# A change to a kernel

A Trainium2 kernel in raw Bass. Each change is traced through the code before it is run; then its result is given, and at the end why.

## The inputs

From the reference program:

~~~python
kernel_name = 'mk_adj_resnorm_d1_adj_r2_607cfe'
_drawn_inputs = setup_inputs
def setup_inputs(seed: int=0):
    np.random.seed(seed)
    _w = jnp.asarray
    def _rec_inputs():
        import jax
        import jax.numpy as jnp
        _gk = jax.random.key(seed)
        x = -0.0002928 + 1 * jax.random.normal(jax.random.fold_in(_gk, 1), (16, 512, 256), jnp.float32)
        _a = jax.random.bernoulli(jax.random.fold_in(_gk, 2), 0.0078125, (16, 512, 512))
        _a = jnp.logical_or(_a, jnp.eye(512, dtype=bool))
        adj = _a.astype(jnp.int32)
        return (x, adj)
    x, adj = _rec_inputs()
    def _L0_gnn_setup():
        import jax, jax.numpy as jnp
        import numpy as np
        B, N, D = (8, 512, 256)
        NH = 8
        DK = D // NH
        key = jax.random.key(seed)
        ks = jax.random.split(key, 6)
        x = jax.random.normal(ks[0], (B, N, D), dtype=jnp.float32)
        adj = jax.random.randint(ks[1], (B, N, N), 0, 2, dtype=jnp.int32)
        adj = jnp.maximum(adj, jnp.eye(N, dtype=jnp.int32)[None])
        s = 1.0 / np.sqrt(D)
        Wq = jax.random.normal(ks[2], (D, D), dtype=jnp.float32) * s
        Wk = jax.random.normal(ks[3], (D, D), dtype=jnp.float32) * s
        Wv = jax.random.normal(ks[4], (D, D), dtype=jnp.float32) * s
        Wo = jax.random.normal(ks[5], (D, D), dtype=jnp.float32) * s
        return {'x': x, 'adj': adj, 'Wq': Wq, 'Wk': Wk, 'Wv': Wv, 'Wo': Wo}
    _L0_gnn_all = _L0_gnn_setup()
    _L0_gnn_in = {k: v for k, v in _L0_gnn_all.items() if k in ('Wq', 'Wk', 'Wv', 'Wo')}
    del _L0_gnn_all
    return {'x': x, 'adj': adj, 'L0_gnn_Wq': _L0_gnn_in['Wq'], 'L0_gnn_Wk': _L0_gnn_in['Wk'], 'L0_gnn_Wv': _L0_gnn_in['Wv'], 'L0_gnn_Wo': _L0_gnn_in['Wo']}
def setup_inputs(seed=0):
    import zlib
    import numpy as np
    out = dict(_drawn_inputs(seed))
    spreads = {}
    factors = {}
    for name, (base, spread) in spreads.items():
        noise = np.random.default_rng([zlib.crc32(name.encode()), seed]).standard_normal(out[name].shape)
        drawn = base * np.exp(spread * noise) if base else spread * noise
        out[name] = jnp.asarray(drawn.astype(out[name].dtype))
    for name, factor in factors.items():
        out[name] = (out[name] * factor).astype(out[name].dtype)
    return out
~~~

## The kernel

This version passes the check below.

~~~python
from contextlib import ExitStack
import concourse.bass as bass
from concourse import mybir
F32 = mybir.dt.float32
F32R = mybir.dt.float32r
BF16 = mybir.dt.bfloat16
I32 = mybir.dt.int32
ALU = mybir.AluOpType
ACT = mybir.ActivationFunctionType
B, N, D, H = 16, 512, 256, 8
DK = D // H
P = 128
NT = N // P
KT = D // P
HG = P // DK
G = H // HG
TILES = H * NT
ROWS = 3 * DK
SCALE = 1.0 / float(DK) ** 0.5
MASKED = -1.0e30
EPS = 1e-5
PACKS = 6 * 16
SEEDED = (0, 1, 2, 3)
AHEAD = 2
ST_BANKS = 3
FIRST, LAST = -3, B
LOOP_FROM, LOOP_TO = 2, B - 4
class Batch:
    def __init__(self, off, j=None, low=0):
        self.off, self.j, self.low = off, j, low
    def plus(self, n):
        return Batch(self.off + n, self.j, self.low)
    @property
    def parity(self):
        return self.off % 2
    @property
    def exists(self):
        return self.j is not None or 0 <= self.off < B
    def count(self, per_batch, k):
        if self.j is None:
            return self.off * per_batch + k
        assert 2 * self.low * per_batch + self.off * per_batch + k > 0
        return self.j * (2 * per_batch) + (self.off * per_batch + k)
    def count_of_parity(self, per_batch, k):
        if self.j is None:
            return (self.off // 2) * per_batch + k
        assert (self.low + self.off // 2) * per_batch + k > 0
        return self.j * per_batch + ((self.off // 2) * per_batch + k)
    @property
    def index(self):
        return self.off if self.j is None else self.j * 2 + self.off
def wait(eng, sem, value):
    if not isinstance(value, int) or value > 0:
        eng.wait_ge(sem, value)
def wait_apart(eng, sem, value, passed):
    if not isinstance(value, int) or value > 0:
        eng.wait_ge(sem, value).then_inc(passed, 1)
def run_periods(eng, period):
    for b in range(FIRST, LOOP_FROM):
        period(Batch(b))
    with eng.Fori(LOOP_FROM // 2, LOOP_TO // 2) as j:
        for off in range(2):
            period(Batch(off, j, LOOP_FROM // 2))
    for b in range(LOOP_TO, LAST + 1):
        period(Batch(b))
EXTRA = [
    ("x_t", 0, 0, 2), ("x_t", 1, 0, 2), ("mask_t", 0, 0, 1), ("max_t", 1, 0, 0),
    ("pv", 1, 0, -1), ("den", 1, 0, -1), ("pv", 1, 1, -1), ("pv", 1, 2, -1),
    ("pv", 1, 3, -1), ("qk", 0, 0, 2), ("qk", 0, 1, 2), ("mask_t", 1, 0, 1),
    ("qk", 1, 0, 2), ("qk", 1, 1, 2), ("v", 0, 0, 1), ("v", 0, 1, 1),
    ("out", 0, 0, -1), ("out", 0, 1, -1), ("out", 1, 0, -1), ("out", 1, 1, -1),
    ("pv", 0, 0, 0), ("den", 0, 0, 0), ("pv", 0, 1, 0), ("pv", 0, 2, 0),
    ("pv", 0, 3, 0), ("max_t", 0, 0, 1), ("qk", 2, 0, 2), ("qk", 2, 1, 2),
    ("qk", 3, 0, 2), ("qk", 3, 1, 2), ("v", 1, 0, 1), ("v", 1, 1, 1),
]
SHORT = [(job, part, rel) for job, part, piece, rel in EXTRA if job != "pv" and piece == 0]
SCALAR_EXTRA = {0: ("x_t", 0, 2), 1: ("x_t", 1, 2), 2: ("mask_t", 0, 1), 3: ("max_t", 1, 0),
                10: ("qk", 0, 2), 11: ("mask_t", 1, 1), 13: ("qk", 1, 2), 15: ("v", 0, 1), 25: ("max_t", 0, 1),
                27: ("qk", 2, 2), 29: ("qk", 3, 2), 31: ("v", 1, 1)}
VECTOR_EXTRA = [(2, "mask", 0, 2), (5, "inv", (1, 0), -1), (6, "inv", (1, 1), -1), (6, "inv", (1, 2), -1),
                (7, "inv", (1, 3), -1), (10, "attn", 1, -1), (11, "qk", 0, 2), (14, "qk", 1, 2), (15, "mask", 1, 2),
                (18, "out", 0, -1), (19, "stats", 0, -1), (20, "out", 1, -1), (21, "inv", (0, 0), 0),
                (22, "inv", (0, 1), 0), (22, "inv", (0, 2), 0), (23, "inv", (0, 3), 0), (24, "stats", 1, -1),
                (24, "mean", 0, -1), (26, "attn", 0, 0), (28, "qk", 2, 2), (30, "qk", 3, 2), (31, "rows", 0, -1)]
def graph_attention(nc, x, adj, wq, wk, wv, wo, out):
    with ExitStack() as ctx:
        def sb(name, shape, dt):
            return ctx.enter_context(nc.sbuf_tensor(name, shape, dt))
        def psum(name):
            return ctx.enter_context(nc.psum_tensor(name, [P, 512], F32))
        def sem(name):
            return ctx.enter_context(nc.semaphore(name))
        w_sb = {n: sb(f"w_{n}", [P, KT, D], F32) for n in "qkvo"}
        ident = sb("ident", [P, P], F32)
        ident_bf = sb("ident_bf", [P, P], BF16)
        ones = sb("ones", [P, DK], F32)
        minus_half = sb("minus_half", [P, NT], F32)
        x_in = sb("x_in", [P, NT, D], F32)
        adj_in = sb("adj_in", [P, NT // 2, N], I32)
        y = sb("y", [P, NT, D], F32)
        mask = [sb(f"mask{p}", [P, NT, N], BF16) for p in range(2)]
        mask_t = [sb(f"mask_t{p}", [P, NT, N], BF16) for p in range(2)]
        x_t = [sb(f"x_t{p}", [P, KT, N], F32) for p in range(2)]
        hi = [[sb(f"hi_{n}{g}", [P, N], F32R) for g in range(G)] for n in "qk"]
        lo = [[sb(f"lo_{n}{g}", [P, N], F32R) for g in range(G)] for n in "qk"]
        q_pack = [sb(f"q_pack{p}", [P, H, N], F32R) for p in range(2)]
        k_pack = [sb(f"k_pack{p}", [P, H, N], F32R) for p in range(2)]
        v_sb = [sb(f"v_sb{p}", [P, NT, D], F32) for p in range(2)]
        row_max = [sb(f"row_max{p}", [P, NT, H], F32) for p in range(2)]
        neg_max = sb("neg_max", [HG, N], F32R)
        probs_t = sb("probs_t", [P, H - 1, NT, N], F32)
        probs_sum = sb("probs_sum", [P, HG, N], F32)
        inv_den = sb("inv_den", [P, N], F32)
        attn_t = [sb(f"attn_t{g}", [P, N], F32) for g in range(G)]
        stats = sb("stats", [P, NT, 6], F32)
        mean_var = sb("mean_var", [P, NT, 2], F32)
        var_eps = sb("var_eps", [P, NT], F32)
        rstd = sb("rstd", [P, NT], F32)
        ps_s = [psum(f"ps_s{i}") for i in range(2)]
        ps_st = [psum(f"ps_st{i}") for i in range(ST_BANKS)]
        ps_pv = psum("ps_pv")
        ps_short = [psum(f"ps_short{i}") for i in range(2)]
        w_loaded = sem("w_loaded")
        x_loaded = sem("x_loaded")
        adj_loaded = sem("adj_loaded")
        residual_loaded = sem("residual_loaded")
        packs_laid = [[sem(f"packs_laid{p}{g}") for g in range(G)] for p in range(2)]
        max_laid = [[sem(f"max_laid{p}{g}") for g in range(G)] for p in range(2)]
        out_stored = sem("out_stored")
        bits_set = sem("bits_set")
        x_t_ready = sem("x_t_ready")
        qk_ready = sem("qk_ready")
        max_t_ready = sem("max_t_ready")
        mask_t_ready = sem("mask_t_ready")
        v_ready = sem("v_ready")
        out_ready = sem("out_ready")
        scores_ready = sem("scores_ready")
        scores_t_ready = sem("scores_t_ready")
        den_ready = sem("den_ready")
        pv_ready = sem("pv_ready")
        mask_seeded = sem("mask_seeded")
        x_t_copied = sem("x_t_copied")
        hi_copied = sem("hi_copied")
        max_copied = sem("max_copied")
        mask_t_copied = sem("mask_t_copied")
        v_copied = sem("v_copied")
        probs_ready = sem("probs_ready")
        consts_made = sem("consts_made")
        mask_made = sem("mask_made")
        lo_copied = sem("lo_copied")
        max_done = sem("max_done")
        inv_den_made = sem("inv_den_made")
        attn_ready = sem("attn_ready")
        residual_added = sem("residual_added")
        stats_made = sem("stats_made")
        mean_var_made = sem("mean_var_made")
        var_eps_made = sem("var_eps_made")
        normed = sem("normed")
        dve_passed = sem("dve_passed")
        sp_passed = sem("sp_passed")
        zeroed = sem("zeroed")
        idents_made = sem("idents_made")
        partly_summed = sem("partly_summed")
        probs_summed = sem("probs_summed")
        rstd_made = sem("rstd_made")
        def buffer_of(h):
            return h if h < H - 1 else HG - 1
        def bank_before(n):
            return n - ST_BANKS if n >= ST_BANKS else (TILES - 1 - (TILES - 1 - n) % ST_BANKS) - TILES
        x_v = x.rearrange("b (t p) d -> b p t d", p=P)
        adj_v = adj.rearrange("b (t p) m -> b p t m", p=P)
        out_v = out.rearrange("b (t p) d -> b p t d", p=P)
        SHORT_READ = {"x_t": (x_t_copied, 2), "qk": (lo_copied, 4), "max_t": (max_copied, 2),
                      "mask_t": (mask_t_copied, 2), "v": (v_copied, 2), "out": (residual_added, 2),
                      "den": (inv_den_made, 2 * NT)}
        def bank_of(job, part):
            return ps_short[[(j, p) for j, p, _ in SHORT].index((job, part)) % 2]
        def wait_short_bank(eng, b, i):
            while True:
                i -= 2
                if i < 0:
                    b, i = b.plus(-1), i + len(SHORT)
                if b.j is None and b.off < FIRST:
                    return
                job, part, rel = SHORT[i]
                if b.plus(rel).exists:
                    s, per = SHORT_READ[job]
                    each = NT if job == "den" else 1
                    wait(eng, s, b.plus(rel).count(per, each * (part + 1)))
                    return
        block = ctx.enter_context(nc.Block())
        @block.sync
        def _(sp):
            for n, w in zip("qkvo", (wq, wk, wv, wo)):
                sp.dma_start(w_sb[n][:, :, :], w.rearrange("(k p) n -> p k n", p=P)).then_inc(w_loaded, 16)
            def lay_out(b, prev, g):
                wait_apart(sp, lo_copied, b.count(4, 2 * g + 2), sp_passed)
                if prev.exists:
                    wait(sp, scores_t_ready, prev.count(TILES, NT * HG * (g + 1)))
                for pack, srcs in ((q_pack, (hi[0], lo[0], hi[0])), (k_pack, (hi[1], hi[1], lo[1]))):
                    for c, src in enumerate(srcs):
                        sp.dma_start(pack[b.parity][c * DK:(c + 1) * DK, g * HG:(g + 1) * HG, :].bitcast(F32),
                                     src[g][:, :].bitcast(F32)).then_inc(packs_laid[b.parity][g], 16)
            def lay_out_max(b, g):
                wait(sp, max_copied, b.count(2, g + 1))
                sp.dma_start(q_pack[b.parity][ROWS:ROWS + 1, g * HG:(g + 1) * HG, :].bitcast(F32),
                             neg_max[:, :].bitcast(F32)).then_inc(max_laid[b.parity][g], 16)
            def load_adj(b, half):
                wait_apart(sp, mask_made, b.count(2, half), sp_passed)
                sp.dma_start(adj_in[:, :, :], adj_v[b.index, :, 2 * half:2 * half + 2, :]).then_inc(adj_loaded, 16)
            def period(b):
                nx, pk, last = b.plus(3), b.plus(2), b.plus(-1)
                if nx.exists:
                    wait_apart(sp, x_t_ready, nx.count(2, 0), sp_passed)
                    sp.dma_start(x_in[:, :, :], x_v[nx.index]).then_inc(x_loaded, 16)
                if b.exists:
                    lay_out_max(b, 1)
                if last.exists:
                    wait_apart(sp, out_stored, last.count(16, 0), sp_passed)
                    sp.dma_start(y[:, :, :], x_v[last.index]).then_inc(residual_loaded, 16)
                if pk.exists:
                    load_adj(pk, 1)
                    lay_out(pk, b, 0)
                if nx.exists:
                    load_adj(nx, 0)
                if b.plus(1).exists:
                    lay_out_max(b.plus(1), 0)
                if last.exists:
                    wait_apart(sp, normed, last.count(1, 1), sp_passed)
                    sp.dma_start(out_v[last.index], y[:, :, :]).then_inc(out_stored, 16)
                if pk.exists:
                    lay_out(pk, b, 1)
            run_periods(sp, period)
            sp.wait_ge(out_stored, 16 * B)
        @block.tensor
        def _(pe):
            pe.wait_ge(idents_made, 2)
            pe.wait_ge(consts_made, 1)
            pe.wait_ge(w_loaded, 64)
            for bank in ps_st:
                for t in range(NT):
                    mm = pe.matmul(bank[:, t * P:(t + 1) * P], ident_bf[:, :], ident_bf[:, :], start=(t == 0),
                                   stop=(t == NT - 1), skip_group_check=True)
            mm.then_inc(bits_set, 1)
            def scores(b, h, t):
                if h % HG == 0 and t == 0:
                    wait(pe, packs_laid[b.parity][h // HG], b.count_of_parity(PACKS, PACKS))
                wait(pe, max_done, b.count(TILES, NT * h + t - 1))
                pe.matmul(ps_s[t % 2][:, :], q_pack[b.parity][0:ROWS, h, t * P:(t + 1) * P],
                          k_pack[b.parity][0:ROWS, h, :], start=True, stop=True).then_inc(scores_ready, 1)
            def scores_transposed(b, h, t):
                if h % HG == 0 and t == 0:
                    wait(pe, max_laid[b.parity][h // HG], b.count_of_parity(16, 16))
                bank, seeded = ps_st[(NT * h + t) % ST_BANKS], t in SEEDED
                if seeded:
                    pe.wait_ge(mask_seeded, b.count(len(SEEDED) * H, len(SEEDED) * h + SEEDED.index(t) + 1))
                else:
                    if h == 0:
                        pe.wait_ge(mask_t_copied, b.count(2, 2))
                    wait(pe, probs_ready, b.count(TILES, bank_before(NT * h + t) + 1))
                mm = pe.matmul(bank[:, :], k_pack[b.parity][0:ROWS + 1, h, t * P:(t + 1) * P],
                               q_pack[b.parity][0:ROWS + 1, h, :], start=not seeded, stop=seeded, skip_group_check=True)
                if not seeded:
                    mm = pe.matmul(bank[:, :], ident_bf[:, :], mask_t[b.parity][:, t, :], start=False, stop=True,
                                   skip_group_check=True)
                mm.then_inc(scores_t_ready, 1)
            def probs_times_v(b, g, t):
                if t == 0:
                    wait(pe, probs_ready, b.count(TILES, NT * HG * (g + 1)))
                    wait(pe, v_copied, b.count(2, 2))
                    wait(pe, attn_ready, b.count(2, g))
                for i in range(HG):
                    h = g * HG + i
                    mm = pe.matmul(ps_pv[i * DK:(i + 1) * DK, :], v_sb[b.parity][:, t, h * DK:(h + 1) * DK],
                                   probs_t[:, buffer_of(h), t, :], start=(t == 0), stop=(t == NT - 1))
                if t == NT - 1:
                    mm.then_inc(pv_ready, 1)
            def denominators(b, g, _, bank):
                wait(pe, probs_summed, b.count(H, HG * (g + 1)))
                for i in range(HG):
                    mm = pe.matmul(bank[i * DK:(i + 1) * DK, :], ones[:, :], probs_sum[:, i, :],
                                   start=True, stop=True)
                mm.then_inc(den_ready, 1)
            def x_transposed(b, k, _, bank):
                pe.wait_ge(x_loaded, b.count(16, 16))
                for t in range(NT):
                    mm = pe.transpose(bank[:, t * P:(t + 1) * P], x_in[:, t, k * P:(k + 1) * P], ident[:, :])
                mm.then_inc(x_t_ready, 1)
            def project_qk(b, u, k, bank):
                wait(pe, x_t_copied, b.count(2, 2))
                g = u // 2
                mm = pe.matmul(bank[:, :], w_sb["qk"[u % 2]][:, k, g * P:(g + 1) * P], x_t[b.parity][:, k, :],
                               start=(k == 0), stop=(k == KT - 1))
                if k == KT - 1:
                    mm.then_inc(qk_ready, 1)
            def project_v(b, u, i, bank):
                t = 2 * u + i
                for k in range(KT):
                    mm = pe.matmul(bank[:, i * D:(i + 1) * D], x_t[b.parity][:, k, t * P:(t + 1) * P],
                                   w_sb["v"][:, k, :], start=(k == 0), stop=(k == KT - 1))
                if i == 1:
                    mm.then_inc(v_ready, 1)
            def max_transposed(b, g, _, bank):
                wait(pe, max_done, b.count(TILES, NT * HG * (g + 1)))
                for t in range(NT):
                    mm = pe.transpose(bank[0:HG, t * P:(t + 1) * P], row_max[b.parity][:, t, g * HG:(g + 1) * HG],
                                      ident[:, :])
                mm.then_inc(max_t_ready, 1)
            def mask_transposed(b, u, _, bank):
                wait(pe, mask_made, b.count(2, 2))
                half = bank[:, :].bitcast(BF16)
                for mt in (2 * u, 2 * u + 1):
                    for t in range(NT):
                        at = (mt % 2) * N + t * P
                        mm = pe.transpose(half[:, at:at + P], mask[b.parity][:, t, mt * P:(mt + 1) * P], ident_bf[:, :])
                mm.then_inc(mask_t_ready, 1)
            def project_out(b, u, i, bank):
                wait(pe, attn_ready, b.count(2, 2))
                t = 2 * u + i
                for g in range(G):
                    mm = pe.matmul(bank[:, i * D:(i + 1) * D], attn_t[g][:, t * P:(t + 1) * P],
                                   w_sb["o"][:, g, :], start=(g == 0), stop=(g == G - 1))
                if i == 1:
                    mm.then_inc(out_ready, 1)
            jobs = {"x_t": x_transposed, "qk": project_qk, "v": project_v, "max_t": max_transposed,
                    "mask_t": mask_transposed, "out": project_out, "den": denominators}
            def period(b):
                for h in range(H):
                    for t in range(NT):
                        if b.exists:
                            scores_transposed(b, h, t)
                        if b.plus(1).exists:
                            scores(b.plus(1), h, t)
                        job, part, piece, rel = EXTRA[NT * h + t]
                        if b.plus(rel).exists and job == "pv":
                            probs_times_v(b.plus(rel), part, piece)
                        elif b.plus(rel).exists:
                            if piece == 0:
                                wait_short_bank(pe, b, SHORT.index((job, part, rel)))
                            jobs[job](b.plus(rel), part, piece, bank_of(job, part))
            run_periods(pe, period)
        @block.scalar
        def _(act):
            def probs(b, h, t):
                if t == 0 and h in (0, HG - 1, H - 1):
                    wait(act, pv_ready, b.count(2, {0: -1, HG - 1: 0, H - 1: 1}[h]))
                act.wait_ge(scores_t_ready, b.count(TILES, NT * h + t + 1))
                act.activation(probs_t[:, buffer_of(h), t, :], ps_st[(NT * h + t) % ST_BANKS][:, :], ACT.Exp,
                               scale=SCALE).then_inc(probs_ready, 1)
            def seed(b, n):
                if n % NT in SEEDED:
                    if n == 0:
                        act.wait_ge(bits_set, 1)
                        act.wait_ge(mask_t_copied, b.count(2, 2))
                    wait(act, probs_ready, b.count(TILES, bank_before(n) + 1))
                    act.copy(ps_st[n % ST_BANKS][:, :], mask_t[b.parity][:, n % NT, :]).then_inc(mask_seeded, 1)
            def copy_x_t(b, k, bank):
                wait(act, v_ready, b.count(2, -2))
                act.wait_ge(x_t_ready, b.count(2, k + 1))
                act.copy(x_t[b.parity][:, k, :], bank[:, :]).then_inc(x_t_copied, 1)
            def copy_hi(b, u, bank):
                g, prev = u // 2, b.plus(-1)
                wait(act, packs_laid[prev.parity][g], prev.count_of_parity(PACKS, PACKS))
                act.wait_ge(qk_ready, b.count(4, u + 1))
                act.copy(hi[u % 2][g][:, :], bank[:, :]).then_inc(hi_copied, 1)
            def copy_v(b, u, bank):
                wait(act, pv_ready, b.count(2, -2))
                act.wait_ge(v_ready, b.count(2, u + 1))
                act.copy(v_sb[b.parity][:, 2 * u:2 * u + 2, :],
                         bank[:, :].rearrange("p (t d) -> p t d", t=2)).then_inc(v_copied, 1)
            def copy_max(b, g, bank):
                if g == 1:
                    act.wait_ge(max_laid[b.parity][0], b.count_of_parity(16, 16))
                elif b.plus(-1).exists:
                    act.wait_ge(max_laid[b.plus(-1).parity][1], b.plus(-1).count_of_parity(16, 16))
                act.wait_ge(max_t_ready, b.count(2, g + 1))
                act.mul(neg_max[:, :], bank[0:HG, :], -1.0).then_inc(max_copied, 1)
            def copy_mask_t(b, u, bank):
                wait(act, scores_t_ready, b.count(TILES, -TILES))
                act.wait_ge(mask_t_ready, b.count(2, u + 1))
                act.copy(mask_t[b.parity][:, 2 * u:2 * u + 2, :],
                         bank[:, :].bitcast(BF16).rearrange("p (t n) -> p t n", t=2)).then_inc(mask_t_copied, 1)
            jobs = {"x_t": copy_x_t, "qk": copy_hi, "v": copy_v, "max_t": copy_max, "mask_t": copy_mask_t}
            def period(b):
                for h in range(H):
                    for t in range(NT):
                        if b.exists:
                            n = NT * h + t
                            probs(b, h, t)
                            if n + AHEAD < TILES:
                                seed(b, n + AHEAD)
                        if NT * h + t in SCALAR_EXTRA:
                            job, part, rel = SCALAR_EXTRA[NT * h + t]
                            if b.plus(rel).exists:
                                jobs[job](b.plus(rel), part, bank_of(job, part))
                        if b.plus(1).exists and NT * h + t >= TILES - AHEAD:
                            seed(b.plus(1), NT * h + t + AHEAD - TILES)
            run_periods(act, period)
        @block.vector
        def _(dve):
            for p in range(2):
                dve.memset(k_pack[p][ROWS:P, :, :].bitcast(F32), 1.0)
            dve.memset(minus_half[:, :], -0.5)
            dve.memset(ones[:, :], 1.0).then_inc(consts_made, 1)
            def maximum(b, h, t):
                if h == 0 and t == 0:
                    wait(dve, max_t_ready, b.count(2, -2))
                    dve.wait_ge(mask_made, b.count(2, 2))
                wait_apart(dve, scores_ready, b.count(TILES, NT * h + t + 1), dve_passed)
                dve.tensor_tensor_reduce(ps_s[t % 2][:, :], ps_s[t % 2][:, :], mask[b.parity][:, t, :], 1.0, -3.0e38,
                                         ALU.add, ALU.max, row_max[b.parity][:, t, h:h + 1]).then_inc(max_done, 1)
            def make_mask(b, half):
                if half == 0:
                    wait(dve, mask_t_ready, b.count(2, -2))
                dve.wait_ge(adj_loaded, b.count(32, 16 * half + 16))
                dve.tensor_scalar(mask[b.parity][:, 2 * half:2 * half + 2, :], adj_in[:, :, :], 0, MASKED,
                                  ALU.is_equal, ALU.mult).then_inc(mask_made, 1)
            def copy_lo(b, u):
                bank = bank_of("qk", u)
                dve.wait_ge(hi_copied, b.count(4, u + 1))
                dve.tensor_tensor(lo[u % 2][u // 2][:, :], bank[:, :], hi[u % 2][u // 2][:, :].bitcast(F32),
                                  ALU.subtract).then_inc(lo_copied, 1)
            def normalise(b, g):
                dve.wait_ge(pv_ready, b.count(2, g + 1))
                wait(dve, out_ready, b.count(2, 0))
                dve.wait_ge(inv_den_made, b.count(2 * NT, NT * (g + 1)))
                dve.scalar_tensor_tensor(out=attn_t[g][:, :], in0=ps_pv[:, :], scalar=0.0, in1=inv_den[:, :],
                                         op0=ALU.max, op1=ALU.mult).then_inc(attn_ready, 1)
            def invert(b, part):
                g, piece = part
                bank = bank_of("den", g)
                if piece == 0:
                    dve.wait_ge(den_ready, b.count(2, g + 1))
                    wait(dve, attn_ready, b.count(2, g))
                at = slice(piece * P, (piece + 1) * P)
                dve.reciprocal(inv_den[:, at], bank[:, at]).then_inc(inv_den_made, 1)
            def add_residual(b, u):
                dve.wait_ge(residual_loaded, b.count(16, 16))
                dve.wait_ge(out_ready, b.count(2, u + 1))
                rows = y[:, 2 * u:2 * u + 2, :].rearrange("p t d -> p (t d)")
                dve.tensor_tensor(rows, bank_of("out", u)[:, :], rows, ALU.add).then_inc(residual_added, 1)
            def statistics(b, u):
                dve.wait_ge(residual_added, b.count(2, u + 1))
                for t in (2 * u, 2 * u + 1):
                    dve.bn_stats(stats[:, t, :], y[:, t, :]).then_inc(stats_made, 1)
            def mean_and_variance(b, _):
                wait_apart(dve, stats_made, b.count(NT, NT), dve_passed)
                for t in range(NT):
                    ins = dve.bn_aggr(mean_var[:, t, :], stats[:, t, :])
                ins.then_inc(mean_var_made, 1)
                dve.wait_ge(mean_var_made, b.count(1, 1))
                dve.tensor_scalar(var_eps[:, :], mean_var[:, :, 1], EPS, None, ALU.add).then_inc(var_eps_made, 1)
            def normalise_rows(b, _):
                dve.wait_ge(rstd_made, b.count(1, 1))
                for t in range(NT):
                    ins = dve.tensor_scalar(y[:, t, :], y[:, t, :], mean_var[:, t, 0:1],
                                            rstd[:, t:t + 1], ALU.subtract, ALU.mult)
                ins.then_inc(normed, 1)
            jobs = {"mask": make_mask, "inv": invert, "attn": normalise, "qk": copy_lo, "out": add_residual,
                    "stats": statistics, "mean": mean_and_variance, "rows": normalise_rows}
            def period(b):
                for h in range(H):
                    for t in range(NT):
                        if b.plus(1).exists:
                            maximum(b.plus(1), h, t)
                        for after, job, part, rel in VECTOR_EXTRA:
                            if after == NT * h + t and b.plus(rel).exists:
                                jobs[job](b.plus(rel), part)
            run_periods(dve, period)
        @block.gpsimd
        def _(pool):
            for n, idt in enumerate((ident, ident_bf)):
                pool.memset(idt[:, :], 0.0).then_inc(zeroed, 1)
                pool.wait_ge(zeroed, n + 1)
                pool.affine_select(out=idt[:, :], in_=idt[:, :], compare_op=ALU.not_equal, fill=1.0, base=0,
                                   pattern=[[-1, P]], channel_multiplier=1).then_inc(idents_made, 1)
            pool.wait_ge(consts_made, 1)
            def sum_probs(b, h):
                g, i = h // HG, h % HG
                if i == 0:
                    wait(pool, den_ready, b.count(2, g))
                pool.wait_ge(probs_ready, b.count(TILES, NT * (h + 1)))
                total, part = probs_sum[:, i, :], probs_t[:, buffer_of(h), :, :]
                pool.tensor_tensor(total, part[:, 0, :], part[:, 1, :], ALU.add).then_inc(partly_summed, 1)
                pool.wait_ge(partly_summed, b.count(2 * H, 2 * h + 1))
                pool.tensor_tensor(total, total, part[:, 2, :], ALU.add).then_inc(partly_summed, 1)
                pool.wait_ge(partly_summed, b.count(2 * H, 2 * h + 2))
                pool.tensor_tensor(total, total, part[:, 3, :], ALU.add).then_inc(probs_summed, 1)
            def period(b):
                last = b.plus(-1)
                for h in range(H):
                    if b.exists:
                        sum_probs(b, h)
                    if h == 4 and last.exists:
                        pool.wait_ge(var_eps_made, last.count(1, 1))
                        pool.tensor_tensor(rstd[:, :], var_eps[:, :], minus_half[:, :], ALU.pow).then_inc(rstd_made, 1)
            run_periods(pool, period)
def kernel(x, adj, L0_gnn_Wq, L0_gnn_Wk, L0_gnn_Wv, L0_gnn_Wo):
    import numpy as np
    import concourse.bacc as bacc
    from concourse.bass_utils import run_bass_kernel_spmd
    nc = bacc.Bacc("TRN2", target_bir_lowering=False, num_devices=1)
    arrays = {"in_x": x, "in_adj": adj, "in_wq": L0_gnn_Wq, "in_wk": L0_gnn_Wk, "in_wv": L0_gnn_Wv, "in_wo": L0_gnn_Wo}
    for name in ("in_wq", "in_wk"):
        arrays[name] = np.asarray(arrays[name]).reshape(D, G, HG, DK).transpose(0, 1, 3, 2).reshape(D, D)
    arrays = {name: np.ascontiguousarray(a) for name, a in arrays.items()}
    ins = [nc.dram_tensor(name, a.shape, mybir.dt.from_np(a.dtype), kind="ExternalInput").ap()
           for name, a in arrays.items()]
    out = nc.dram_tensor("out", (B, N, D), F32, kind="ExternalOutput").ap()
    graph_attention(nc, *ins, out)
    result = run_bass_kernel_spmd(nc, [arrays], core_ids=[0])
    return result.results[0]["out"]
~~~

## The check

Each version is built for the chip and then run in the instruction-level simulator with its race detector on. The run must end, and the outputs must be finite and agree with the reference within bounds. A version can fail by a data race, a semaphore race, a deadlock, NaN or inf, wrong values, a read of memory that it has not written, or a refusal by the build. The simulator fills memory that was never written with NaN and refuses most reads of bytes that still belong to an earlier tile.

## Change 1, to the kernel above

~~~diff
--- before.py
+++ after.py
@@ -24,6 +24,7 @@
 AHEAD = 2
 ST_BANKS = 3
 FIRST, LAST = -3, B
+LEAD = 12
 LOOP_FROM, LOOP_TO = 2, B - 4
 class Batch:
     def __init__(self, off, j=None, low=0):
@@ -49,6 +50,8 @@
     @property
     def index(self):
         return self.off if self.j is None else self.j * 2 + self.off
+def tile_at(b, n):
+    return b.plus(n // TILES), n % TILES
 def wait(eng, sem, value):
     if not isinstance(value, int) or value > 0:
         eng.wait_ge(sem, value)
@@ -63,25 +66,26 @@
             period(Batch(off, j, LOOP_FROM // 2))
     for b in range(LOOP_TO, LAST + 1):
         period(Batch(b))
+RSTD_AFTER = 8
 EXTRA = [
-    ("x_t", 0, 0, 2), ("x_t", 1, 0, 2), ("mask_t", 0, 0, 1), ("max_t", 1, 0, 0),
-    ("pv", 1, 0, -1), ("den", 1, 0, -1), ("pv", 1, 1, -1), ("pv", 1, 2, -1),
-    ("pv", 1, 3, -1), ("qk", 0, 0, 2), ("qk", 0, 1, 2), ("mask_t", 1, 0, 1),
-    ("qk", 1, 0, 2), ("qk", 1, 1, 2), ("v", 0, 0, 1), ("v", 0, 1, 1),
+    ("x_t", 0, 0, 2), ("max_t", 1, 0, 0), ("x_t", 1, 0, 2), ("mask_t", 0, 0, 1),
     ("out", 0, 0, -1), ("out", 0, 1, -1), ("out", 1, 0, -1), ("out", 1, 1, -1),
     ("pv", 0, 0, 0), ("den", 0, 0, 0), ("pv", 0, 1, 0), ("pv", 0, 2, 0),
-    ("pv", 0, 3, 0), ("max_t", 0, 0, 1), ("qk", 2, 0, 2), ("qk", 2, 1, 2),
-    ("qk", 3, 0, 2), ("qk", 3, 1, 2), ("v", 1, 0, 1), ("v", 1, 1, 1),
+    ("pv", 0, 3, 0), ("mask_t", 1, 0, 1), ("qk", 0, 0, 2), ("qk", 0, 1, 2),
+    ("qk", 1, 0, 2), ("max_t", 0, 0, 1), ("qk", 1, 1, 2), ("v", 0, 0, 1),
+    ("v", 0, 1, 1), ("qk", 2, 0, 2), ("qk", 2, 1, 2), ("v", 1, 0, 1),
+    ("v", 1, 1, 1), ("pv", 1, 0, 0), ("den", 1, 0, 0), ("pv", 1, 1, 0),
+    ("pv", 1, 2, 0), ("pv", 1, 3, 0), ("qk", 3, 0, 2), ("qk", 3, 1, 2),
 ]
 SHORT = [(job, part, rel) for job, part, piece, rel in EXTRA if job != "pv" and piece == 0]
-SCALAR_EXTRA = {0: ("x_t", 0, 2), 1: ("x_t", 1, 2), 2: ("mask_t", 0, 1), 3: ("max_t", 1, 0),
-                10: ("qk", 0, 2), 11: ("mask_t", 1, 1), 13: ("qk", 1, 2), 15: ("v", 0, 1), 25: ("max_t", 0, 1),
-                27: ("qk", 2, 2), 29: ("qk", 3, 2), 31: ("v", 1, 1)}
-VECTOR_EXTRA = [(2, "mask", 0, 2), (5, "inv", (1, 0), -1), (6, "inv", (1, 1), -1), (6, "inv", (1, 2), -1),
-                (7, "inv", (1, 3), -1), (10, "attn", 1, -1), (11, "qk", 0, 2), (14, "qk", 1, 2), (15, "mask", 1, 2),
-                (18, "out", 0, -1), (19, "stats", 0, -1), (20, "out", 1, -1), (21, "inv", (0, 0), 0),
-                (22, "inv", (0, 1), 0), (22, "inv", (0, 2), 0), (23, "inv", (0, 3), 0), (24, "stats", 1, -1),
-                (24, "mean", 0, -1), (26, "attn", 0, 0), (28, "qk", 2, 2), (30, "qk", 3, 2), (31, "rows", 0, -1)]
+SCALAR_EXTRA = [(0, "x_t", 0, 2), (1, "max_t", 1, 0), (2, "x_t", 1, 2), (3, "mask_t", 0, 1), (13, "mask_t", 1, 1),
+                (15, "qk", 0, 2), (17, "max_t", 0, 1), (18, "qk", 1, 2), (20, "v", 0, 1), (22, "qk", 2, 2),
+                (24, "v", 1, 1), (31, "qk", 3, 2)]
+VECTOR_EXTRA = [(2, "mask", 0, 2), (6, "out", 0, -1), (7, "stats", 0, -1), (8, "out", 1, -1), (9, "stats", 1, -1),
+                (10, "mean", 0, -1), (10, "inv", (0, 0), 0), (11, "inv", (0, 1), 0), (12, "inv", (0, 2), 0),
+                (13, "inv", (0, 3), 0), (14, "attn", 0, 0), (15, "mask", 1, 2), (16, "qk", 0, 2), (18, "rows", 0, -1),
+                (19, "qk", 1, 2), (23, "qk", 2, 2), (27, "inv", (1, 0), 0), (28, "inv", (1, 1), 0),
+                (29, "inv", (1, 2), 0), (30, "inv", (1, 3), 0), (31, "attn", 1, 0), (31, "qk", 3, 2)]
 def graph_attention(nc, x, adj, wq, wk, wv, wo, out):
     with ExitStack() as ctx:
         def sb(name, shape, dt):
@@ -120,7 +124,7 @@
         ps_st = [psum(f"ps_st{i}") for i in range(ST_BANKS)]
         ps_pv = psum("ps_pv")
         ps_short = [psum(f"ps_short{i}") for i in range(2)]
-        w_loaded = sem("w_loaded")
+        w_loaded = {n: sem(f"w_{n}_loaded") for n in "qkvo"}
         x_loaded = sem("x_loaded")
         adj_loaded = sem("adj_loaded")
         residual_loaded = sem("residual_loaded")
@@ -160,6 +164,7 @@
         sp_passed = sem("sp_passed")
         zeroed = sem("zeroed")
         idents_made = sem("idents_made")
+        ones_row_made = sem("ones_row_made")
         partly_summed = sem("partly_summed")
         probs_summed = sem("probs_summed")
         rstd_made = sem("rstd_made")
@@ -173,9 +178,13 @@
         SHORT_READ = {"x_t": (x_t_copied, 2), "qk": (lo_copied, 4), "max_t": (max_copied, 2),
                       "mask_t": (mask_t_copied, 2), "v": (v_copied, 2), "out": (residual_added, 2),
                       "den": (inv_den_made, 2 * NT)}
-        def bank_of(job, part):
+        def bank_of(job, part, b):
+            if job == "qk" and b.j is None and b.off == 0:
+                return (ps_s[0], ps_s[1], ps_pv, ps_st[0])[part]
             return ps_short[[(j, p) for j, p, _ in SHORT].index((job, part)) % 2]
         def wait_short_bank(eng, b, i):
+            if b.j is None and b.off == FIRST + 1 and SHORT[i][0] == "qk":
+                return
             while True:
                 i -= 2
                 if i < 0:
@@ -191,8 +200,6 @@
         block = ctx.enter_context(nc.Block())
         @block.sync
         def _(sp):
-            for n, w in zip("qkvo", (wq, wk, wv, wo)):
-                sp.dma_start(w_sb[n][:, :, :], w.rearrange("(k p) n -> p k n", p=P)).then_inc(w_loaded, 16)
             def lay_out(b, prev, g):
                 wait_apart(sp, lo_copied, b.count(4, 2 * g + 2), sp_passed)
                 if prev.exists:
@@ -209,34 +216,33 @@
                 wait_apart(sp, mask_made, b.count(2, half), sp_passed)
                 sp.dma_start(adj_in[:, :, :], adj_v[b.index, :, 2 * half:2 * half + 2, :]).then_inc(adj_loaded, 16)
             def period(b):
-                nx, pk, last = b.plus(3), b.plus(2), b.plus(-1)
+                prev, mid, pk, nx = b.plus(-1), b.plus(1), b.plus(2), b.plus(3)
+                if b.exists:
+                    lay_out_max(b, 1)
+                if pk.exists:
+                    load_adj(pk, 1)
+                if mid.exists:
+                    lay_out(mid, prev, 1)
                 if nx.exists:
                     wait_apart(sp, x_t_ready, nx.count(2, 0), sp_passed)
                     sp.dma_start(x_in[:, :, :], x_v[nx.index]).then_inc(x_loaded, 16)
+                    load_adj(nx, 0)
+                if mid.exists:
+                    lay_out_max(mid, 0)
+                if prev.exists:
+                    wait_apart(sp, normed, prev.count(1, 1), sp_passed)
+                    sp.dma_start(out_v[prev.index], y[:, :, :]).then_inc(out_stored, 16)
+                if pk.exists:
+                    lay_out(pk, b, 0)
                 if b.exists:
-                    lay_out_max(b, 1)
-                if last.exists:
-                    wait_apart(sp, out_stored, last.count(16, 0), sp_passed)
-                    sp.dma_start(y[:, :, :], x_v[last.index]).then_inc(residual_loaded, 16)
-                if pk.exists:
-                    load_adj(pk, 1)
-                    lay_out(pk, b, 0)
-                if nx.exists:
-                    load_adj(nx, 0)
-                if b.plus(1).exists:
-                    lay_out_max(b.plus(1), 0)
-                if last.exists:
-                    wait_apart(sp, normed, last.count(1, 1), sp_passed)
-                    sp.dma_start(out_v[last.index], y[:, :, :]).then_inc(out_stored, 16)
-                if pk.exists:
-                    lay_out(pk, b, 1)
+                    wait_apart(sp, out_stored, b.count(16, 0), sp_passed)
+                    sp.dma_start(y[:, :, :], x_v[b.index]).then_inc(residual_loaded, 16)
             run_periods(sp, period)
             sp.wait_ge(out_stored, 16 * B)
         @block.tensor
         def _(pe):
             pe.wait_ge(idents_made, 2)
             pe.wait_ge(consts_made, 1)
-            pe.wait_ge(w_loaded, 64)
             for bank in ps_st:
                 for t in range(NT):
                     mm = pe.matmul(bank[:, t * P:(t + 1) * P], ident_bf[:, :], ident_bf[:, :], start=(t == 0),
@@ -251,6 +257,8 @@
             def scores_transposed(b, h, t):
                 if h % HG == 0 and t == 0:
                     wait(pe, max_laid[b.parity][h // HG], b.count_of_parity(16, 16))
+                    if b.j is None and b.off < 2:
+                        pe.wait_ge(ones_row_made, b.off + 1)
                 bank, seeded = ps_st[(NT * h + t) % ST_BANKS], t in SEEDED
                 if seeded:
                     pe.wait_ge(mask_seeded, b.count(len(SEEDED) * H, len(SEEDED) * h + SEEDED.index(t) + 1))
@@ -288,12 +296,16 @@
                 mm.then_inc(x_t_ready, 1)
             def project_qk(b, u, k, bank):
                 wait(pe, x_t_copied, b.count(2, 2))
+                if b.j is None and b.off == 0 and u < 2:
+                    pe.wait_ge(w_loaded["qk"[u]], 16)
                 g = u // 2
                 mm = pe.matmul(bank[:, :], w_sb["qk"[u % 2]][:, k, g * P:(g + 1) * P], x_t[b.parity][:, k, :],
                                start=(k == 0), stop=(k == KT - 1))
                 if k == KT - 1:
                     mm.then_inc(qk_ready, 1)
             def project_v(b, u, i, bank):
+                if b.j is None and b.off == 0:
+                    pe.wait_ge(w_loaded["v"], 16)
                 t = 2 * u + i
                 for k in range(KT):
                     mm = pe.matmul(bank[:, i * D:(i + 1) * D], x_t[b.parity][:, k, t * P:(t + 1) * P],
@@ -316,6 +328,8 @@
                 mm.then_inc(mask_t_ready, 1)
             def project_out(b, u, i, bank):
                 wait(pe, attn_ready, b.count(2, 2))
+                if b.j is None and b.off == 0:
+                    pe.wait_ge(w_loaded["o"], 16)
                 t = 2 * u + i
                 for g in range(G):
                     mm = pe.matmul(bank[:, i * D:(i + 1) * D], attn_t[g][:, t * P:(t + 1) * P],
@@ -325,22 +339,24 @@
             jobs = {"x_t": x_transposed, "qk": project_qk, "v": project_v, "max_t": max_transposed,
                     "mask_t": mask_transposed, "out": project_out, "den": denominators}
             def period(b):
-                for h in range(H):
-                    for t in range(NT):
-                        if b.exists:
-                            scores_transposed(b, h, t)
-                        if b.plus(1).exists:
-                            scores(b.plus(1), h, t)
-                        job, part, piece, rel = EXTRA[NT * h + t]
-                        if b.plus(rel).exists and job == "pv":
-                            probs_times_v(b.plus(rel), part, piece)
-                        elif b.plus(rel).exists:
-                            if piece == 0:
-                                wait_short_bank(pe, b, SHORT.index((job, part, rel)))
-                            jobs[job](b.plus(rel), part, piece, bank_of(job, part))
+                for pos, (job, part, piece, rel) in enumerate(EXTRA):
+                    batch, n = tile_at(b, pos + LEAD)
+                    if batch.exists:
+                        scores_transposed(batch, n // NT, n % NT)
+                    if b.plus(1).exists:
+                        scores(b.plus(1), pos // NT, pos % NT)
+                    batch = b.plus(rel)
+                    if batch.exists and job == "pv":
+                        probs_times_v(batch, part, piece)
+                    elif batch.exists:
+                        if piece == 0:
+                            wait_short_bank(pe, b, SHORT.index((job, part, rel)))
+                        jobs[job](batch, part, piece, bank_of(job, part, batch))
             run_periods(pe, period)
         @block.scalar
         def _(act):
+            for n, w in zip("qkvo", (wq, wk, wv, wo)):
+                act.dma_start(w_sb[n][:, :, :], w.rearrange("(k p) n -> p k n", p=P)).then_inc(w_loaded[n], 16)
             def probs(b, h, t):
                 if t == 0 and h in (0, HG - 1, H - 1):
                     wait(act, pv_ready, b.count(2, {0: -1, HG - 1: 0, H - 1: 1}[h]))
@@ -382,24 +398,19 @@
                          bank[:, :].bitcast(BF16).rearrange("p (t n) -> p t n", t=2)).then_inc(mask_t_copied, 1)
             jobs = {"x_t": copy_x_t, "qk": copy_hi, "v": copy_v, "max_t": copy_max, "mask_t": copy_mask_t}
             def period(b):
-                for h in range(H):
-                    for t in range(NT):
-                        if b.exists:
-                            n = NT * h + t
-                            probs(b, h, t)
-                            if n + AHEAD < TILES:
-                                seed(b, n + AHEAD)
-                        if NT * h + t in SCALAR_EXTRA:
-                            job, part, rel = SCALAR_EXTRA[NT * h + t]
-                            if b.plus(rel).exists:
-                                jobs[job](b.plus(rel), part, bank_of(job, part))
-                        if b.plus(1).exists and NT * h + t >= TILES - AHEAD:
-                            seed(b.plus(1), NT * h + t + AHEAD - TILES)
+                for pos in range(TILES):
+                    batch, n = tile_at(b, pos + LEAD)
+                    if batch.exists:
+                        probs(batch, n // NT, n % NT)
+                    batch, n = tile_at(b, pos + LEAD + AHEAD)
+                    if batch.exists:
+                        seed(batch, n)
+                    for after, job, part, rel in SCALAR_EXTRA:
+                        if after == pos and b.plus(rel).exists:
+                            jobs[job](b.plus(rel), part, bank_of(job, part, b.plus(rel)))
             run_periods(act, period)
         @block.vector
         def _(dve):
-            for p in range(2):
-                dve.memset(k_pack[p][ROWS:P, :, :].bitcast(F32), 1.0)
             dve.memset(minus_half[:, :], -0.5)
             dve.memset(ones[:, :], 1.0).then_inc(consts_made, 1)
             def maximum(b, h, t):
@@ -416,7 +427,7 @@
                 dve.tensor_scalar(mask[b.parity][:, 2 * half:2 * half + 2, :], adj_in[:, :, :], 0, MASKED,
                                   ALU.is_equal, ALU.mult).then_inc(mask_made, 1)
             def copy_lo(b, u):
-                bank = bank_of("qk", u)
+                bank = bank_of("qk", u, b)
                 dve.wait_ge(hi_copied, b.count(4, u + 1))
                 dve.tensor_tensor(lo[u % 2][u // 2][:, :], bank[:, :], hi[u % 2][u // 2][:, :].bitcast(F32),
                                   ALU.subtract).then_inc(lo_copied, 1)
@@ -428,7 +439,7 @@
                                          op0=ALU.max, op1=ALU.mult).then_inc(attn_ready, 1)
             def invert(b, part):
                 g, piece = part
-                bank = bank_of("den", g)
+                bank = bank_of("den", g, b)
                 if piece == 0:
                     dve.wait_ge(den_ready, b.count(2, g + 1))
                     wait(dve, attn_ready, b.count(2, g))
@@ -438,7 +449,7 @@
                 dve.wait_ge(residual_loaded, b.count(16, 16))
                 dve.wait_ge(out_ready, b.count(2, u + 1))
                 rows = y[:, 2 * u:2 * u + 2, :].rearrange("p t d -> p (t d)")
-                dve.tensor_tensor(rows, bank_of("out", u)[:, :], rows, ALU.add).then_inc(residual_added, 1)
+                dve.tensor_tensor(rows, bank_of("out", u, b)[:, :], rows, ALU.add).then_inc(residual_added, 1)
             def statistics(b, u):
                 dve.wait_ge(residual_added, b.count(2, u + 1))
                 for t in (2 * u, 2 * u + 1):
@@ -459,13 +470,12 @@
             jobs = {"mask": make_mask, "inv": invert, "attn": normalise, "qk": copy_lo, "out": add_residual,
                     "stats": statistics, "mean": mean_and_variance, "rows": normalise_rows}
             def period(b):
-                for h in range(H):
-                    for t in range(NT):
-                        if b.plus(1).exists:
-                            maximum(b.plus(1), h, t)
-                        for after, job, part, rel in VECTOR_EXTRA:
-                            if after == NT * h + t and b.plus(rel).exists:
-                                jobs[job](b.plus(rel), part)
+                for pos in range(TILES):
+                    if b.plus(1).exists:
+                        maximum(b.plus(1), pos // NT, pos % NT)
+                    for after, job, part, rel in VECTOR_EXTRA:
+                        if after == pos and b.plus(rel).exists:
+                            jobs[job](b.plus(rel), part)
             run_periods(dve, period)
         @block.gpsimd
         def _(pool):
@@ -474,6 +484,10 @@
                 pool.wait_ge(zeroed, n + 1)
                 pool.affine_select(out=idt[:, :], in_=idt[:, :], compare_op=ALU.not_equal, fill=1.0, base=0,
                                    pattern=[[-1, P]], channel_multiplier=1).then_inc(idents_made, 1)
+            for p in range(2):
+                pool.wait_ge(idents_made if p == 0 else ones_row_made, 2 - p)
+                pool.memset(k_pack[p][ROWS:P, :, :].bitcast(F32), 1.0).then_inc(ones_row_made, 1)
+            pool.wait_ge(ones_row_made, 2)
             pool.wait_ge(consts_made, 1)
             def sum_probs(b, h):
                 g, i = h // HG, h % HG
@@ -488,10 +502,11 @@
                 pool.tensor_tensor(total, total, part[:, 3, :], ALU.add).then_inc(probs_summed, 1)
             def period(b):
                 last = b.plus(-1)
-                for h in range(H):
-                    if b.exists:
-                        sum_probs(b, h)
-                    if h == 4 and last.exists:
+                for pos in range(0, TILES, NT):
+                    batch, n = tile_at(b, pos + LEAD)
+                    if batch.exists:
+                        sum_probs(batch, n // NT)
+                    if pos == RSTD_AFTER and last.exists:
                         pool.wait_ge(var_eps_made, last.count(1, 1))
                         pool.tensor_tensor(rstd[:, :], var_eps[:, :], minus_half[:, :], ALU.pow).then_inc(rstd_made, 1)
             run_periods(pool, period)
~~~

### Trace

1. The hunks, in order.
- `LEAD = 12` and `tile_at`: transposed scores, probs, seeds and sums run 12 tiles early.
- `EXTRA`, `SCALAR_EXTRA`, `VECTOR_EXTRA`: a new order; `pv`, `den`, `inv` and `attn` of group 1 move to rel 0.
- `w_loaded` becomes four semaphores, and the weight DMAs move from SP to ACT.
- `bank_of` takes a batch; batch 0's `qk` uses `ps_s[0]`, `ps_s[1]`, `ps_pv`, `ps_st[0]` and skips `wait_short_bank`.
- The SP period is reordered; the residual load now covers `b`.
- The `k_pack` ones rows move from DVE to Pool, with `ones_row_made`.
- `RSTD_AFTER = 8`.

2. Tile schedule. In period b, position pos handles tile pos+12: batch b tiles 12..31 at pos 0..19, then batch b+1 tiles 0..11 at pos 20..31. Period -1 pos 20 is batch 0 tile 0. In period 15, batch 16 does not exist. PE, ACT and Pool share the formula; Pool steps 0, 4, ..., 28 give h = 3..7, then 0..2. All 32 tiles are covered once. In the `Fori`, off reaches 2 through `plus(1)`; `count_of_parity` uses 2//2 = 1 and parity 0, which agrees.

3. Seeds. `seed(batch, pos+14)` gives batch b+1 tile 0 at pos 18. `bank_before(0)` is -2, tile 30 of b, whose probs are issued just before at pos 18. Tile 1 needs tile 31 (pos 19) and tile 2 needs tile 29. Every `probs_ready` value waited on has been issued earlier on ACT. `mask_t_copied` part 1 is at ACT pos 13, ahead of pos 18.

4. Do batch 0's borrowed banks collide? The jobs run in period -2, which is `FIRST + 1`.
- `ps_s`: `scores(0,0,0)` waits `packs_laid[0][0]`, whose DMAs follow `lo_copied` ≥ 2. Both reads of u=0 and u=1 are therefore over, the ACT read through `hi_copied`.
- `ps_st[0]`, u=3: ACT's `seed(0,0)` writes it in period -1 after `mask_t_copied` 2. `mask_made` 2 alone comes at DVE pos 15, before `copy_lo(0,3)` at pos 31, so that chain does not suffice.
- The SHORT order is x_t0, max1, x_t1, mask_t0, out0, out1, den0, mask_t1, qk0, qk1, max0, v0, qk2, v1, den1, qk3. In period -1, mask_t0 (index 3) walks to index 1, where batch -1 is absent, then to index 15 of period -2: qk3 of batch 0, giving `lo_copied` ≥ 4. PE takes that before the transpose that leads to `mask_t_copied`, so the seed is ordered.
- `ps_pv`, u=2: the first `probs_times_v` is in period 0, after the same PE wait.

5. Does the borrowed `ps_st[0]` lose its written bits? `project_qk` with k=0 uses `start=True` over all 512 columns and 128 partitions, and k=1 accumulates. The Trainium skill's PSUM page states that a clearing matmul also sets the bits of what it writes, and that engine copies leave the bits alone. The bits are set when the seeded `start=False` matmul arrives.

6. Real short banks. x_t0 and x_t1 both use bank 0, and x_t1 waits for x_t0's copy. Walking a steady period:
- den0 waits out0 (DVE pos 6);
- mask_t1 waits out1 (pos 8);
- qk0 waits den0's inverse (pos 13; PE is at pos 14);
- max0 at PE pos 17 waits lo of qk0 (DVE pos 16);
- v0 at pos 19 waits lo of qk1 at DVE pos 19, whose `maximum` needs scores of pos 19, issued before the job;
- qk2 waits max0, v1 waits v0, den1 at pos 26 waits qk2's lo (pos 23), qk3 waits v1.

In period 16, out1 walks through the absent jobs to out1 of period 15, which followed max1 there. No cycle and no missing owner.

7. SP order. Period b runs max g1 of b, adj half 1 of b+2, packs g1 of b+1, x of b+3, adj half 0 of b+3, max g0 of b+1, store of b-1, packs g0 of b+2, residual of b.
- Packs g1 of b+1 wait for all 32 `scores_t_ready` of b-1, finished at period b-1 pos 19; PE needs these packs at pos 16.
- Adj half 0 of b+3 needs both masks of b+2 (DVE pos 15), whose half 1 was loaded earlier.
- Max g0 needs ACT pos 17; PE needs it at pos 20.
- The store waits for `rows` at DVE pos 18.
- Packs g0 of b+2 need lo at pos 19.

The residual load waits for the store of b-1, `out_stored` 16·b, before overwriting `y`; the residual of b is used in period b+1.

8. Can probs overwrite live data? Batch b+1 h=0 (ACT pos 20) waits `pv_ready` 2b+1, PE pos 12. h=3 (next period, pos 0) waits 2b+2, PE pos 29. h=7 (pos 16) waits 2b+1. Pool also reads those buffers: den0 is at PE pos 9, between pv pieces at 8 and 10..12, and den1 at 26, between 25 and 27..29. Each den waits `probs_summed`, so every final `pv_ready` also implies Pool has finished.

9. Pool stall. At pos 20, `sum_probs(b+1,0)` waits `den_ready` 2b+2, produced at PE pos 26. That den needs `probs_summed` for h=7, issued at Pool pos 16; PE pos 20..26 need nothing newer from Pool. At pos 8 Pool waits `var_eps_made`, DVE pos 10. DVE's `inv` (0,0) there follows `mean`, and den0 needs only h=3 from Pool pos 0. `rows` at pos 18 then gets `rstd_made`.

10. Normalisation reuse. `attn` g0 at pos 14 follows pv at PE pos 12; g1 at pos 31 follows pv at 29. `out_ready` 2b protects `attn_t`. Project-out at pos 4 of the next period needs attn g1, already at pos 31.

11. Ones rows. Pool's memsets cover partitions 96..127. `scores` reads only `0:ROWS`, that is 0..95. `scores_transposed` reads row 96 and waits `ones_row_made` 1 for batch 0 and 2 for batch 1. Pool waits for the first increment before the second memset, so a wait for 1 cannot be met by the other one. No DMA of packs touches those `k_pack` rows.

12. Weights. Each load has its own semaphore, waited for 16 by PE before q, k, v and o are first read; later users follow on PE. The DMA page allows plain copies issued from ACT. The removed common wait of 64 leaves no unguarded weight.

13. Loop counts. With low = 1, `wait_short_bank` reaches off = -1 at indices 14 and 15 only, and its counts stay positive. `prev` in `lay_out` gives 32 - 32·... at off -1: 64 - 32 + 32 = 64, positive. No assertion trips.

14. Weighing. The riskiest new access is ACT's seed into `ps_st[0]` after batch 0's borrowed qk3. It is closed by the `wait(eng, s, b.plus(rel).count(per, each * (part + 1)))` reached from mask_t0. No race, cycle, stale bit or unwritten read was found, so the forecast is that the version passes.

Verdict before the run: it passes the check (chance of passing: 87 in 100).

### Result

The version passed the check.

## Why change 1 passed

A near version failed with a data race:

~~~text
RaceCondition: Serialization hazard (Pool instruction with Q7 core 6 writing SBUF partitions 96-111 then Pool instruction with Q7 core 0 writing SBUF partitions 96-111): the earlier instruction is Pool instruction #9 and engine Pool is only synchronized with Pool instructions through #8 when the current instruction issues; two Q7 cores both reading, or both writing, the same 16 SBUF partitions at the same time can corrupt data and hang the Pool engine (seen on trn2 hardware). Make the Pool engine wait for the earlier instruction's completion before it issues the current one.
Earlier instruction:
[cut]
~~~

From that version to this one:

~~~diff
--- before.py
+++ after.py
@@ -486,5 +486,7 @@
                                    pattern=[[-1, P]], channel_multiplier=1).then_inc(idents_made, 1)
             for p in range(2):
+                pool.wait_ge(idents_made if p == 0 else ones_row_made, 2 - p)
                 pool.memset(k_pack[p][ROWS:P, :, :].bitcast(F32), 1.0).then_inc(ones_row_made, 1)
+            pool.wait_ge(ones_row_made, 2)
             pool.wait_ge(consts_made, 1)
             def sum_probs(b, h):
~~~

The rule comes from the message: two Q7 cores must not both write the same 16 SBUF partitions unless Pool waits for the earlier instruction's completion. Cores count from an operand's start partition.

`pool.memset(k_pack[p][ROWS:P, :, :].bitcast(F32), 1.0)` starts at partition 96, so core 0 writes 96-111. The identity instructions start at partition 0, so there core 6 covers 96-111. The near version issued the first such memset with no Pool wait. Its message names core 6 writing, then core 0 writing, synchronised only through #8 while the earlier instruction is #9. The pair is likely the second `affine_select`, on `ident_bf`, then the `p == 0` memset.

Here `pool.wait_ge(idents_made if p == 0 else ones_row_made, 2 - p)` waits for `idents_made` 2 before that memset. `pool.wait_ge(ones_row_made, 2)` orders both memsets before `sum_probs`, whose full-height `tensor_tensor` again puts core 6 on 96-111; that second pair alone is not run.

In the original kernel these memsets were `dve.memset`, so no Pool core wrote the ones rows. The GPSIMD page of the Trainium skill agrees that consecutive Pool instructions are no barrier between cores.

On a chip. No chip run of this version is shown, and a pass in the simulator leaves that open.

The trace in hindsight. The forecast was right, but no step closed the risk the near version exposes. Step 11 came nearest: it had partitions 96..127 and the wait before the second memset, yet treated the waits only as a matter of which increment meets PE's wait. It never asked which Q7 core writes 96-111, and it skipped both the `idents_made` wait and the final `ones_row_made` wait.

Step 14 named ACT's seed into `ps_st[0]` as riskiest; its closing chain through `lo_copied` 4 recounts correctly.

Step 8 has one false number. Following batch b+1, it says "h=7 (pos 16) waits 2b+1"; `b.count(2, 1)` for batch b+1 is 2b+3. The order still holds, since that pv ends at PE pos 12.

The pass settles, for the simulator, the doubts on borrowed banks, Pool stalls and loop counts.

To carry over. When work moves onto Pool with operands starting at a partition other than 0, work out which Q7 core covers each 16 partitions in the neighbouring Pool instructions, and find a completion wait wherever different cores write the same ones.
